# A change to a kernel

A Trainium2 kernel in raw Bass. Each change is traced through the code before it is run; then its result is given, and at the end why.

## The inputs

The reference program's inputs, by name, type and shape:

~~~text
x: float32 [4, 512, 128]
ctx_1024: float32 [4, 32, 128]
mask_BxS2_bk0: bool [4, 32]
mask_BxSxS2_if1: int32 [4, 512, 32]
g_xattn: float32 [4]
g_ffn: float32 [4]
L0_xattn_Wq: float32 [128, 128]
L0_xattn_bq: float32 [128]
L0_xattn_Wk: float32 [128, 128]
L0_xattn_bk: float32 [128]
L0_xattn_Wv: float32 [128, 128]
L0_xattn_bv: float32 [128]
L0_xattn_Wo: float32 [128, 128]
L0_xattn_bo: float32 [128]
L0_ffn_weight: float32 [128, 128]
L0_ffn_bias: float32 [128]
L0_ffn_delta_w: float32 [128, 4]
L0_ffn_delta_act: float32 [1]
L1_xattn_Wq: float32 [128, 128]
L1_xattn_bq: float32 [128]
L1_xattn_Wk: float32 [128, 128]
L1_xattn_bk: float32 [128]
L1_xattn_Wv: float32 [128, 128]
L1_xattn_bv: float32 [128]
L1_xattn_Wo: float32 [128, 128]
L1_xattn_bo: float32 [128]
L1_ffn_Wr: float32 [128, 8]
L1_ffn_br: float32 [8]
L1_ffn_W1: float32 [8, 128, 512]
L1_ffn_b1: float32 [8, 512]
L1_ffn_g1: float32 [8, 512]
L1_ffn_be1: float32 [8, 512]
L1_ffn_W2: float32 [8, 512, 128]
L1_ffn_b2: float32 [8, 128]
L1_ffn_g2: float32 [8, 128]
L1_ffn_be2: float32 [8, 128]
L2_xattn_ln1_g: float32 [128]
L2_xattn_ln1_b: float32 [128]
L2_xattn_ln2_g: float32 [128]
L2_xattn_ln2_b: float32 [128]
L2_xattn_Wq: float32 [128, 1024]
L2_xattn_Wkv: float32 [128, 2048]
L2_xattn_Wo: float32 [1024, 128]
L2_ffn_w_ln1: float32 [128]
L2_ffn_Wq: float32 [128, 1024]
L2_ffn_Wkva: float32 [128, 48]
L2_ffn_Wkvb: float32 [16, 512]
L2_ffn_Wo: float32 [1024, 128]
L2_ffn_w_ln2: float32 [128]
L2_ffn_Wgate: float32 [128, 8]
L2_ffn_expert_bias: float32 [8]
L2_ffn_Wg: float32 [8, 128, 64]
L2_ffn_Wu: float32 [8, 128, 64]
L2_ffn_Wd: float32 [8, 64, 128]
L2_ffn_sWg: float32 [1, 128, 64]
L2_ffn_sWu: float32 [1, 128, 64]
L2_ffn_sWd: float32 [1, 64, 128]
L3_xattn_rms_scale: float32 [128]
L3_xattn_q_w: float32 [4, 128, 32]
L3_xattn_kv_w: float32 [2, 1, 128, 32]
L3_xattn_out_w: float32 [4, 32, 128]
L3_ffn_gate_w: float32 [64, 128]
L3_ffn_gate_bias: float32 [64]
L3_ffn_eg_w: float32 [64, 64, 128]
L3_ffn_eu_w: float32 [64, 64, 128]
L3_ffn_ed_w: float32 [64, 128, 64]
L3_ffn_sg_w: float32 [128, 128]
L3_ffn_su_w: float32 [128, 128]
L3_ffn_sd_w: float32 [128, 128]
~~~

## The kernel

This version passes the check below. Parts that the changes do not touch are left out, as marked.

~~~python
import concourse.bass as bass
from concourse import mybir
from collections import namedtuple
from contextlib import ExitStack
import numpy as np
FP32 = mybir.dt.float32
BF16 = mybir.dt.bfloat16
I32 = mybir.dt.int32
ALU = mybir.AluOpType
ACT = mybir.ActivationFunctionType
AX = mybir.AxisListType
P = 128
B, S, D = 4, 512, 128
T = S // P
K = 32
# ... lines 16 to 19 left out
H1, HD1 = 16, 8
H2, HD2 = 16, 64
PAIRS = H2 * HD2 // P
# ... lines 23 to 35 left out
def record(**fields):
    return namedtuple("Record", fields)(**fields)
def flamingo_kernel(nc, a, at, early_at, out):
    with ExitStack() as ctx:
        sem_sets = ({}, {})
        def sems(parity, *names):
            for n in names:
                if n not in sem_sets[parity]:
                    sem_sets[parity][n] = ctx.enter_context(nc.semaphore(f"{n}_{'even' if parity == 0 else 'odd'}"))
            return record(**{n: sem_sets[parity][n] for n in names})
        def clear_set(sp, parity):
            for q in sem_sets[parity].values():
# ... lines 48 to 53 left out
        def bank(i, n=1):
            return psum[:, 512 * i:512 * (i + n)]
        def chained(eng, sem, start=0):
            count = [start]
            def link(instruction):
                count[0] += 1
                instruction.then_inc(sem, 1)
                eng.wait_ge(sem, count[0])
# ... lines 62 to 74 left out
        region_a = sb("region_a", [P, 5 * H2 * HD2 + PAIRS * NK2])
        region_b = sb("region_b", [P, PAIRS * S])
        region_c = sb("region_c", [P, T * H2 * HD2])
# ... lines 78 to 84 left out
        hmask1, hmask3 = resident("hmask1", H1), resident("hmask3", H3)
# ... lines 86 to 95 left out
        wq2, wkv2, wo2 = resident("wq2", H2 * HD2), resident("wkv2", 2 * H2 * HD2), resident("wo2", PAIRS, D)
# ... lines 97 to 106 left out
        mq2, mqt2 = early("mq2", H2, HD2), early("mqt2", 4, D)
# ... lines 108 to 122 left out
        mqa = sb("mqa", [P, H2, 64])
        mqb = sb("mqb", [P, H2, 64])
# ... lines 125 to 149 left out
        kblk1 = sb("kblk1", [P, H1, K])
# ... lines 151 to 163 left out
        qt = part(region_b, 0, [P, S])
        big = part(region_c, 0, [P, T, 512])
        probs = part(region_c, T * 512, [P, T, 512])
        pt = sb("pt", [P, 2, 512])
        red = sb("red", [P, T * H1])
        red2 = sb("red2", [P, T * H1])
        qtt = part(region_b, 0, [P, PAIRS, S])
        ktt = part(region_a, 5 * H2 * HD2, [P, PAIRS, NK2])
        kvt = sb("kvt", [P, NK2])
        vtok = part(region_a, 0, [P, 5, H2 * HD2])
        aot = part(region_c, 0, [P, PAIRS, S])
        mask1 = part(pt[:, 0, :], 0, [P, T, K]).bitcast(I32)
        psb = sb("psb", [P, 3, NK2])
        ptb = sb("ptb", [P, 2, 5, P])
        nmax = sb("nmax", [P, T * H2])
        psum_of = sb("psum_of", [P, T * H2])
        rinv = sb("rinv", [P, T * H2])
        latv = sb("latv", [P, T, 2 * LAT])
        qpad = sb("qpad", [P, 2, S])
# ... lines 183 to 199 left out
        gate_t = pt[0:E8, 0, :]
        def over(ap, axis, shape):
            return ap.unsqueeze(axis).broadcast_to(shape)
        def fp4_quantise(link, xb, groups, exp2_d, work, amax, scale):
            n = xb.shape[1]
            wide = [P, n, 32]
            w = record(a=work[0], b=work[1])
            link(nc.vector.tensor_reduce(amax, xb, AX.X, ALU.max, apply_absolute_value=True))
# ... lines 208 to 211 left out
            link(nc.vector.reciprocal(amax, scale))
            link(nc.vector.tensor_tensor(w.a, xb, over(amax, 2, wide), ALU.mult))
# ... lines 214 to 216 left out
            link(nc.vector.tensor_tensor(w.a, w.a, w.b, ALU.add))
            link(nc.vector.tensor_tensor(w.a, w.a, w.b, ALU.subtract))
            return nc.vector.tensor_tensor(w.a, w.a, over(scale, 2, wide), ALU.mult)
        b1_parts = part(region_c, 2048, [E8, 3, F1 // 2]).bitcast(BF16)
        w2_gained = nc.dram_tensor("w2_gained", (P, E8 * FC, D), FP32, kind="Internal").ap()
        s = sems(0, "zeroed", "loaded", "act", "dve", "pool", "pe", "rows", "wq_ready", "w2_scaled")
        big_r = big[:, 0, 0:P].rearrange("p (g k) -> p g k", k=32)
        big_r2 = big[:, 1, 0:P].rearrange("p (g k) -> p g k", k=32)
        with nc.Block() as block:
# ... lines 226 to 228 left out
            def _(sp):
                sp.dma_start(region_b[:, :], a["early"]).then_inc(s.loaded, 16)
                for j in range(6):
                    lo, hi = third * j, (third * (j + 1) if j < 5 else a["weights"].shape[1])
                    sp.dma_start(weights[:, lo:hi], a["weights"][:, lo:hi]).then_inc(s.loaded, 16)
# ... lines 234 to 243 left out
            def _(act):
# ... lines 245 to 256 left out
                link(nc.scalar.activation(mqa[:, :, 32:48],
                                          bank(0)[:, 0:256].rearrange("p (h l) -> p h l", l=LAT),
                                          ACT.Copy, scale=rtmp[:, 0:1]))
                act.wait_ge(s.pe, 2)
                link(nc.scalar.activation(mvo[:, :, :], bank(1).rearrange("p (c d) -> p c d", c=4),
                                          ACT.Copy))
                act.wait_ge(s.wq_ready, 2)
                link(nc.scalar.activation(wqt0[:, :], bank(2)[:, 0:P], ACT.Copy))
# ... lines 265 to 305 left out
            def _(dve):
# ... lines 307 to 311 left out
                nc.vector.memset(qpad[:, :, :], 0.0)
# ... lines 313 to 317 left out
                link(fp4_quantise(link, fw0[:, :, :], 4, exp2_w[:, :], (big_r, big_r2), red[:, 0:4], red2[:, 0:4]))
                nc.vector.tensor_scalar(scale3[:, :], rs3[:, :], 1.0, None, ALU.add).then_inc(s.wq_ready, 1)
# ... lines 320 to 342 left out
                nc.vector.tensor_tensor(bias2[:, :], psum[:, 4 * 512:6 * 512], b2, ALU.add)
                nc.vector.tensor_tensor(w2[:, :, :], w2[:, :, :], over(g1[:, :], 2, [P, E8 * FC, D]),
# ... lines 345 to 351 left out
        NORM = ("stat", "mv", "rstd", "xn", "xt", "xnt")
# ... lines 353 to 358 left out
        def norm_rstd(pool, s, second_eps=None):
            pool.wait_ge(s.mv, T)
            link = chained(pool, s.rstd)
            if second_eps is None:
                link(nc.gpsimd.tensor_scalar(rtmp[:, :], mv[:, :, 1], LN_EPS, None, ALU.add))
                nc.gpsimd.tensor_tensor(rstd[:, :], rtmp[:, :], neg_half[:, :], ALU.pow).then_inc(s.rstd, 1)
                return
            link(nc.gpsimd.tensor_scalar(rtmp[:, :], mv[:, :, 1], 1.0 + second_eps, second_eps * LN_EPS,
                                         ALU.mult, ALU.add))
            nc.gpsimd.tensor_tensor(rstd2[:, :], rtmp[:, :], neg_half[:, :], ALU.pow).then_inc(s.rstd, 1)
        def norm_apply(dve, s, steps, scale, dst, sem):
            dve.wait_ge(s.rstd, steps)
            for t in range(T):
                nc.vector.tensor_scalar(dst[:, t, :], x[:, t, :], mv[:, t, 0:1], scale[:, t:t + 1],
                                        ALU.subtract, ALU.mult).then_inc(sem, 1)
        def transpose_tokens(pe, s, src, dst):
            for t in range(T):
                pe.wait_ge(s.xn, t + 1)
                mm = nc.tensor.transpose(dst[:, P * t:P * (t + 1)], src[:, t, :], ident[:, :])
            mm.then_inc(s.xt, 1)
        def softmax_vector(dve, link, s, psum_view, cap, g, j=0, stage=None):
            sc = big[:, j, 0:g * K].rearrange("p (g k) -> p g k", k=K)
            ex = probs[:, j, 0:g * K].rearrange("p (g k) -> p g k", k=K)
            mx, rs = red[:, g * j:g * j + g], red2[:, g * j:g * j + g]
            if stage in (None, 0):
# ... lines 384 to 389 stand in the diff
                link(nc.vector.reciprocal(rs, mx))
                nc.vector.tensor_tensor(ex, ex, over(rs, 2, [P, g, K]), ALU.mult).then_inc(s.p, 1)
        def softmax_exp(act, s, g, j=0):
            act.wait_ge(s.shifted, j + 1)
            nc.scalar.activation(probs[:, j, 0:g * K], big[:, j, 0:g * K], ACT.Exp).then_inc(s.exp, 1)
        def top2_vector(dve, link, s, logits, bias):
            l8, e8, c8 = lg[:, :, 0:8], lge[:, :, 0:8], comb[:, :, 0:8]
            wide = [P, T, 8]
            link(nc.vector.tensor_tensor(l8, logits, over(bias[:, :], 1, wide), ALU.add))
            for t in range(T):
                mm = nc.vector.max(m8[:, t, :], lg[:, t, 0:8])
            link(mm)
            nc.vector.tensor_tensor(e8, l8, m8[:, :, 0:1].broadcast_to(wide), ALU.subtract).then_inc(s.gshift, 1)
            link(nc.vector.tensor_tensor(c8, l8, m8[:, :, 1:2].broadcast_to(wide), ALU.is_ge))
            dve.wait_ge(s.gexp, 1)
            link(nc.vector.tensor_tensor(c8, c8, e8, ALU.mult))
            link(nc.vector.tensor_reduce(gsum[:, :], c8, AX.X, ALU.add))
            link(nc.vector.reciprocal(gsum[:, :], gsum[:, :]))
            nc.vector.tensor_tensor(c8, c8, over(gsum[:, :], 2, wide), ALU.mult).then_inc(s.comb, 1)
# ... lines 409 to 415 stand in the diff
        f2 = sems(1, *NORM, "pq", "cosm", "sinm", "rot", "lat", "latv", "vq", "s", "mx", "ex", "tp", "pev", "cev", "o", "ri", "on", "qp", "pn", "y", "y1")
        e2 = sems(0, *NORM, "logits", "gshift", "gexp", "comb", "g", "silu", "hu", "hc", "ht", "hts", "y", "dve", "x")
        a3 = sems(1, *NORM, "q", "cosm", "sinm", "qt", "sc", "shifted", "exp", "p", "pt", "pts", "y", "dve")
        e3 = sems(0, *NORM, "logits", "sig", "comb", "g", "silu", "hu", "hc", "ht", "hts", "y", "dve", "x", "stored")
        def context_block(b):
            s = c0
            with nc.Block() as block:
                @block.sync
                def _(sp):
                    clear_set(sp, 0)
# ... lines 426 to 458 left out
                def _(act):
# ... lines 460 to 464 left out
                    nc.scalar.activation(ctx_nt[:, :], bank(3)[:, 0:K], ACT.Copy).then_inc(s.cact, 1)
# ... lines 466 to 468 left out
                    nc.scalar.activation(vt3[:, :], bank(6)[:, 0:K], ACT.Copy).then_inc(s.cact, 1)
                    act.wait_ge(s.vo, 2)
                    nc.scalar.activation(vo1[:, :, :], bank(2).rearrange("p (c d) -> p c d", c=4), ACT.Copy)
                    act.wait_ge(s.vo, 3)
                    nc.scalar.activation(vo3[:, :], bank(4)[:, 0:P], ACT.Copy).then_inc(s.cact, 1)
                @block.gpsimd
                def _(pool):
# ... lines 476 to 478 left out
                    link(nc.gpsimd.tensor_tensor(hr[0:K, 0, 0:1], hr[0:K, 0, 0:1], mv[0:K, 0, 1:2], ALU.add))
                    link(nc.gpsimd.tensor_scalar(hr[0:K, 0, 0:1], hr[0:K, 0, 0:1], 1e-6, None, ALU.add))
                    link(nc.gpsimd.tensor_scalar(hr[0:K, 0, 1:2], mv[0:K, 0, 1:2], LN_EPS, None, ALU.add))
                    link(nc.gpsimd.tensor_tensor(hr[0:K, 1, 0:2], hr[0:K, 0, 0:2], neg_half[0:K, 0:2], ALU.pow))
                    pool.wait_ge(s.kv, 4)
                    for dst, src in ((kblk1, kt1), (vblk1, vt1)):
                        nc.gpsimd.tensor_tensor(dst[:, :, :], over(src[:, :], 1, [P, H1, K]),
                                                over(hmask1[:, :], 2, [P, H1, K]), ALU.mult).then_inc(s.blk, 1)
                    pool.wait_ge(s.cact, 2)
                    pool.wait_ge(s.kvx, 1)
                    for dst, src in ((kblk3, kt3[:, 0, :]), (vblk3, vt3[:, :])):
                        nc.gpsimd.tensor_tensor(dst[:, :, :], over(src, 1, [P, H3, K]),
                                                over(hmask3[:, :], 2, [P, H3, K]), ALU.mult).then_inc(s.blk, 1)
                @block.vector
                def _(dve):
# ... lines 494 to 498 left out
                    for cap, fill in ((cap0, ATTN_FILL), (cap3, GEMMA_FILL)):
                        link(nc.vector.tensor_copy(cap[:, :], mask0[:, :]))
                        link(nc.vector.tensor_scalar(captmp[:, 0, :], cap[:, :], -fill, fill, ALU.mult, ALU.add))
                        link(nc.vector.scalar_tensor_tensor(out=cap[:, :], in0=cap[:, :], scalar=BIG,
                                                            in1=captmp[:, 0, :], op0=ALU.mult, op1=ALU.add))
                    link(nc.vector.tensor_scalar(cap1[:, :, :], mask1[:, :, :], 0.0, None, ALU.not_equal))
                    link(nc.vector.tensor_scalar(captmp[:, :, :], cap1[:, :, :], -ATTN_FILL, ATTN_FILL, ALU.mult, ALU.add))
                    link(nc.vector.scalar_tensor_tensor(out=cap1[:, :, :], in0=cap1[:, :, :], scalar=BIG,
                                                        in1=captmp[:, :, :], op0=ALU.mult, op1=ALU.add))
# ... lines 508 to 512 left out
                    nc.vector.tensor_tensor(vo0[:, :], bank(1)[0:K, 0:D], bo0[0:K, :], ALU.add)
# ... lines 514 to 516 left out
                    nc.vector.tensor_tensor(kt3[:, 0, :], kt3[:, 0, :], kt3[:, 1, :], ALU.add).then_inc(s.kvx, 1)
        def small_attention(s, layer, rstd_eps, heads, scale):
            width = heads * K
            cap = cap0 if layer == 0 else cap3
            g = T * heads
            with nc.Block() as block:
# ... lines 523 to 533 left out
                def _(dve):
# ... lines 535 to 537 left out
                    if layer == 3:
                        dve.wait_ge(s.q, 2)
                        nc.vector.tensor_tensor(qt[:, :], bank(1), cosq3[:, :], ALU.mult).then_inc(s.cosm, 1)
                        nc.vector.tensor_tensor(pt[:, 0, :], bank(2), sinq3[:, :], ALU.mult).then_inc(s.cosm, 1)
                        dve.wait_ge(s.cosm, 2)
                        nc.vector.tensor_tensor(qt[:, :], qt[:, :], pt[:, 0, :], ALU.add).then_inc(s.qt, 1)
                    dve.wait_ge(s.sc, 1)
                    softmax_vector(dve, link, s, bank(3)[:, 0:T * width].rearrange("p (g k) -> p g k", k=K),
                                   over(cap[:, :], 1, [P, g, K]), g)
                    dve.wait_ge(s.y, 1)
                    nc.vector.scalar_tensor_tensor(out=x[:, :, :], in0=bank(5).rearrange("p (t d) -> p t d", t=T),
                                                   scalar=gate[:, 0, layer:layer + 1], in1=x[:, :, :],
                                                   op0=ALU.mult, op1=ALU.add)
                @block.scalar
                def _(act):
                    act.wait_ge(s.xt, 1)
                    nc.scalar.activation(xnt[:, :], bank(0), ACT.Copy).then_inc(s.xnt, 1)
                    if layer == 0:
                        act.wait_ge(s.q, 1)
                        nc.scalar.activation(qt[:, :], bank(1), ACT.Identity, bias=wq0s[:, 0:1],
                                             scale=scale).then_inc(s.qt, 1)
                    softmax_exp(act, s, g)
                    act.wait_ge(s.pt, 1)
                    nc.scalar.activation(pt[0:width, 0, :], bank(4)[0:width, :], ACT.Copy).then_inc(s.pts, 1)
                @block.tensor
                def _(pe):
# ... lines 564 to 571 left out
                    pe.wait_ge(s.qt, 1)
                    keys = kt0[:, :] if layer == 0 else kblk3[:, :, :].rearrange("p h k -> p (h k)")
                    for t in range(T):
                        mm = nc.tensor.matmul(bank(3)[:, width * t:width * (t + 1)], qt[:, P * t:P * (t + 1)],
                                              keys, start=True, stop=True)
                    mm.then_inc(s.sc, 1)
                    pe.wait_ge(s.p, 1)
                    for t in range(T):
                        mm = nc.tensor.transpose(bank(4)[0:width, P * t:P * (t + 1)],
                                                 probs[:, 0, width * t:width * (t + 1)], ident[:, :])
                    mm.then_inc(s.pt, 1)
                    pe.wait_ge(s.pts, 1)
                    vo = vo0 if layer == 0 else vo3
                    for t in range(T):
                        mm = nc.tensor.matmul(bank(5)[:, P * t:P * (t + 1)], pt[0:width, 0, P * t:P * (t + 1)],
                                              vo[:, :], start=True, stop=True)
                    mm.then_inc(s.y, 1)
        def fp4_block():
            s = f0
            with nc.Block() as block:
# ... lines 592 to 598 left out
                def _(dve):
# ... lines 600 to 606 left out
                    fp4_quantise(link, blocks_of, 16, exp2_a[:, 0:1].broadcast_to([P, 16]), (q, tmp),
                                 red[:, 0:16], red2[:, 0:16]).then_inc(s.xn, T)
                    dve.wait_ge(s.y, 1)
                    link(nc.vector.tensor_tensor(acc[:, :, :], bank(1).rearrange("p (t d) -> p t d", t=T),
                                                 over(fb0[:, :], 1, [P, T, D]), ALU.add))
                    nc.vector.scalar_tensor_tensor(out=x[:, :, :], in0=acc[:, :, :], scalar=gate[:, 1, 0:1],
                                                   in1=x[:, :, :], op0=ALU.mult, op1=ALU.add)
                @block.scalar
                def _(act):
                    act.wait_ge(s.xt, 1)
                    nc.scalar.activation(xnt[:, :], bank(0), ACT.Copy).then_inc(s.xnt, 1)
                @block.tensor
                def _(pe):
                    transpose_tokens(pe, s, xn, bank(0))
                    pe.wait_ge(s.xnt, 1)
                    for t in range(T):
                        mm = nc.tensor.matmul(bank(1)[:, P * t:P * (t + 1)], xnt[:, P * t:P * (t + 1)], wqt0[:, :],
                                              start=True, stop=True)
# ... lines 625 to 630 stand in the diff
                    clear_set(sp, 1)
# ... lines 632 to 637 stand in the diff
                    norm_stats(dve, s, x)
                    norm_apply(dve, s, 2, rstd, xn, s.xn)
# ... lines 640 to 648 stand in the diff
                                                 over(bo1[:, :], 1, [P, T, D]), ALU.add))
                    nc.vector.scalar_tensor_tensor(out=x[:, :, :], in0=acc[:, :, :], scalar=gate[:, 0, 1:2],
                                                   in1=x[:, :, :], op0=ALU.mult, op1=ALU.add)
                @block.scalar
                def _(act):
                    act.wait_ge(s.xt, 1)
                    nc.scalar.activation(xnt[:, :], bank(0), ACT.Copy).then_inc(s.xnt, 1)
                    act.wait_ge(s.q, 1)
                    nc.scalar.activation(qt[:, :], bank(1), ACT.Identity, bias=bq1s[:, 0:1],
                                         scale=float(HD1) ** -0.5).then_inc(s.qt, 1)
                    def copy(t):
                        act.wait_ge(s.pt, t + 1)
                        if t >= 2:
                            act.wait_ge(s.y, t - 1)
                        nc.scalar.activation(pt[:, t % 2, :], bank(4 + t % 2), ACT.Copy).then_inc(s.pts, 1)
                    for t in range(T):
                        softmax_exp(act, s, H1, t)
                        if t >= 1:
                            copy(t - 1)
                    copy(T - 1)
                @block.tensor
                def _(pe):
                    transpose_tokens(pe, s, xn, bank(0))
                    pe.wait_ge(s.xnt, 1)
# ... lines 673 to 686 stand in the diff
                        for c in range(4):
# ... lines 688 to 700 stand in the diff
            with nc.Block() as block:
                @block.sync
                def _(sp):
                    clear_set(sp, 0)
                    sp.wait_ge(experts_1, 32)
                @block.gpsimd
                def _(pool):
                    norm_rstd(pool, s)
                    link = chained(pool, s.pool)
                    def hidden(i):
                        pool.wait_ge(s.hmv, i + 1)
                        link(nc.gpsimd.tensor_scalar(hr[:, i % 2, 0:1], hmv[:, i % 2, 1:2], LN_EPS, None, ALU.add))
# ... lines 713 to 716 left out
                    def rows_scale(e):
                        pool.wait_ge(s.ymv, T * (e + 1))
                        link(nc.gpsimd.tensor_scalar(rtmp[:, :], mv[:, :, 1], LN_EPS, None, ALU.add))
                        link(nc.gpsimd.tensor_tensor(rtmp[:, :], rtmp[:, :], neg_half[:, :], ALU.pow))
                        nc.gpsimd.tensor_tensor(rstd2[:, :], rtmp[:, :], comb[:, :, e], ALU.mult).then_inc(s.yrstd, 1)
                    def rows_gain(e):
                        pool.wait_ge(s.yn, T * (e + 1))
                        y = ysb[:, e % 2, :, :]
                        nc.gpsimd.tensor_tensor(y, y, over(g2[:, D * e:D * e + D], 1, [P, T, D]),
                                                ALU.mult).then_inc(s.ygain, 1)
                    def rows_add(e):
# ... lines 728 to 730 left out
                        nc.gpsimd.tensor_tensor(acc[:, :, :], acc[:, :, :], ysb[:, e % 2, :, :],
                                                ALU.add).then_inc(s.acc, 1)
                    for i in range(n_items + 7):
                        if i < n_items:
                            hidden(i)
                        for lag, stage in ((4, rows_scale), (5, rows_gain), (6, rows_add)):
                            if i >= T + lag and (i - lag) % T == 0:
                                stage((i - lag) // T - 1)
                @block.scalar
                def _(act):
                    act.wait_ge(s.xt, 1)
                    nc.scalar.activation(xnt[:, :], bank(0), ACT.Copy).then_inc(s.xnt, 1)
# ... lines 743 to 749 left out
                    def copy_hidden(i):
# ... lines 751 to 753 left out
                        nc.scalar.activation(htb[:, i % 2, :], bank(3 + i % 2), ACT.Copy).then_inc(s.hts, 1)
# ... lines 755 to 759 left out
                    for i in range(n_items + 4):
                        if i == 2:
                            act.wait_ge(s.gt, 1)
                            nc.scalar.activation(gate_t, bank(7)[0:E8, :], ACT.Copy).then_inc(s.gts, 1)
# ... lines 764 to 770 left out
                def _(dve):
# ... lines 772 to 787 left out
                    def rows_bias(e):
# ... lines 789 to 791 left out
                        nc.vector.tensor_tensor(ysb[:, e % 2, :, :], bank(5 + e % 2).rearrange("p (t d) -> p t d", t=T),
                                                over(bias2[:, D * e:D * e + D], 1, [P, T, D]), ALU.add).then_inc(s.yb, 1)
# ... lines 794 to 807 left out
                    for i in range(n_items + 6):
# ... lines 809 to 815 left out
                        for lag, stage in ((3, rows_bias), (4, rows_stats), (5, rows_norm)):
                            if i >= T + lag and (i - lag) % T == 0:
                                stage((i - lag) // T - 1)
                    dve.wait_ge(s.acc, E8)
                    nc.vector.scalar_tensor_tensor(out=x[:, :, :], in0=acc[:, :, :], scalar=gate[:, 1, 1:2],
                                                   in1=x[:, :, :], op0=ALU.mult, op1=ALU.add)
                @block.tensor
                def _(pe):
# ... lines 824 to 847 left out
                    def turn(i):
                        pe.wait_ge(s.hn, i + 1)
                        if i >= 2:
                            pe.wait_ge(s.hts, i - 1)
                        for c in range(FC):
                            mm = nc.tensor.transpose(bank(3 + i % 2)[:, P * c:P * (c + 1)],
                                                     hn[:, i % 2, P * c:P * (c + 1)], ident[:, :])
                        mm.then_inc(s.ht, 1)
# ... lines 856 to 867 left out
                    for i in range(n_items + 3):
# ... lines 869 to 872 left out
                        if 2 <= i <= n_items + 1:
                            turn(i - 2)
                        if i >= 3:
                            down(i - 3)
        def attend(s, spec):
            n_items = H2 * T
            per = P // spec.vw
            groups = H2 // per
            def s_bank(i):
                return psum[:, 1024 * (i % 2):1024 * (i % 2) + 1024]
            def t_bank(i):
                return bank(4 + i % 2)
            o_bank, c_bank = bank(6), bank(7)
            def keys(i):
                return spec.keys(i % T)
# ... lines 888 to 899 stand in the diff
                def scores(i):
                    h, t, n = i // T, i % T, keys(i)
                    if i >= 2:
                        pe.wait_ge(s.ex, i - 1)
                    if t == 0:
                        pe.wait_ge(s.qp, h + 1)
                    q = qpad[:, h % 2, P * t:P * (t + 1)]
                    mm = nc.tensor.matmul(s_bank(i)[:, 0:min(n, 512)], q, spec.kt(h, 0, min(n, 512)),
                                          start=True, stop=True)
                    if spec.causal:
                        mm = nc.tensor.matmul(s_bank(i)[:, n - P:n], ident_h[:, :], causal_h[:, :],
                                              start=False, stop=True, skip_group_check=True)
                    if n > 512:
                        mm = nc.tensor.matmul(s_bank(i)[:, 512:n], q, spec.kt(h, 512, n), start=True, stop=True)
                    mm.then_inc(s.s, 1)
                def turn(i):
                    pe.wait_ge(s.pn, i + 1)
                    if i >= 2:
                        pe.wait_ge(s.pev, i - 1)
                    for k in range(min(keys(i), 512) // P):
                        mm = nc.tensor.transpose(t_bank(i)[:, P * k:P * (k + 1)], psb[:, i % 3, P * k:P * (k + 1)],
                                                 ident[:, :])
                    if keys(i) > 512:
                        if i >= 1:
                            pe.wait_ge(s.cev, i)
                        mm = nc.tensor.transpose(c_bank[0:K, 0:P], psb[:, i % 3, 512:512 + K], ident[:, :])
                    mm.then_inc(s.tp, 1)
                def values(i):
                    h, t = i // T, i % T
                    pe.wait_ge(s.pev, i + 1)
                    if keys(i) > 512:
                        pe.wait_ge(s.cev, i + 1)
                    if i % (per * T) == 0 and i > 0:
                        pe.wait_ge(s.on, i // (per * T))
                    if i == 0:
                        spec.values_ready(pe)
                    lo = spec.vw * (h % per)
                    n_k = (keys(i) + P - 1) // P
                    for k in range(n_k):
                        mm = nc.tensor.matmul(o_bank[lo:lo + spec.vw, P * t:P * (t + 1)], spec.v(h, k),
                                              ptb[:, i % 2, k, :], start=(k == 0), stop=(k == n_k - 1))
                    mm.then_inc(s.o, 1)
                for i in range(n_items + 3):
                    if i < n_items:
                        scores(i)
                    if 2 <= i < n_items + 2:
                        turn(i - 2)
                    if i >= 3:
                        values(i - 3)
# ... lines 949 to 954 left out
            def vector(dve):
                def row_max(i):
                    dve.wait_ge(s.s, i + 1)
                    nc.vector.tensor_reduce(nmax[:, i:i + 1], s_bank(i)[:, 0:keys(i)], AX.X, ALU.max,
                                            negate=True).then_inc(s.mx, 1)
                def normalise(i):
                    dve.wait_ge(s.ex, i + 1)
                    nc.vector.reciprocal(rinv[:, i:i + 1], psum_of[:, i:i + 1]).then_inc(s.ri, 1)
# ... lines 963 to 977 left out
            def scalar(act):
                def exps(i):
                    n = keys(i)
                    act.wait_ge(s.mx, i + 1)
                    if i >= 3:
                        act.wait_ge(s.tp, i - 2)
                    nc.scalar.activation(psb[:, i % 3, 0:n], s_bank(i)[:, 0:n], ACT.Exp, bias=nmax[:, i:i + 1],
                                         accum_out=psum_of[:, i:i + 1]).then_inc(s.ex, 1)
                def copy_tiles(i):
# ... lines 987 to 989 left out
                        act.wait_ge(s.o, i - 1)
                    nc.scalar.activation(ptb[:, i % 2, 0:n // P, :], t_bank(i)[:, 0:n].rearrange("p (k q) -> p k q", q=P),
                                         ACT.Copy).then_inc(s.pev, 1)
                def copy_heads(i):
                    act.wait_ge(s.o, i + 1)
                    nc.scalar.activation(aot[:, i // (per * T), :], o_bank, ACT.Copy).then_inc(s.on, 1)
                for i in range(n_items + 3):
                    if i < n_items:
                        exps(i)
                    if 2 <= i < n_items + 2:
# ... lines 1000 to 1006 stand in the diff
            @block.vector
            def _(dve):
                nc.vector.tensor_copy(ident_h[:, :], ident[:, :])
                nc.vector.tensor_copy(causal_h[:, :], causal[:, :])
        def attention_2():
            s = a2
            spec = record(
                vw=HD2, causal=False, wo=wo2,
                keys=lambda t: NK2,
                kt=lambda h, lo, hi: ktt[:, h // 2, lo:hi],
                v=lambda h, k: vtok[:, k, HD2 * h:HD2 * (h + 1)],
                queries_ready=lambda pool, h: pool.wait_ge(s.ev_act, h // 2 + 1),
                values_ready=lambda pe: pe.wait_ge(s.vq, 10))
            heads = attend(s, spec)
            jobs = []
            for c in range(PAIRS):
                jobs.append(("q", c, 0, S))
                jobs.append(("k", c, 0, S))
            jobs_kc = PAIRS
            with nc.Block() as block:
# ... lines 1027 to 1030 left out
                def _(pool):
# ... lines 1032 to 1035 left out
                    heads.gpsimd(pool)
                @block.tensor
                def _(pe):
                    transpose_tokens(pe, s, xn, bank(7))
                    pe.wait_ge(s.xnt, 1)
                    for c in range(PAIRS):
# ... lines 1042 to 1044 left out
                    for n, (kind, c, lo, hi) in enumerate(jobs):
                        w = wq2 if kind == "q" else wkv2
                        if n >= 4:
                            pe.wait_ge(s.ev_act, n // 2 - 1) if n % 2 == 0 else pe.wait_ge(s.ev_dve, n // 2)
                        nc.tensor.matmul(bank(n % 4), w[:, P * c:P * (c + 1)], kvt[:, 0:S], start=True,
                                         stop=True).then_inc(s.pq, 1)
                    for n in range(10):
# ... lines 1052 to 1055 left out
                        nc.tensor.matmul(bank(4 + n % 2)[0:rows, :], kvt[:, P * k:P * k + rows],
                                         wkv2[:, H2 * HD2 + 512 * half:H2 * HD2 + 512 * (half + 1)],
                                         start=True, stop=True).then_inc(s.pq, 1)
                    pe.wait_ge(s.ev_act, PAIRS)
                    pe.wait_ge(s.ev_dve, PAIRS + 1)
                    pe.wait_ge(s.vq, 10)
                    heads.tensor(pe)
                @block.scalar
                def _(act):
                    act.wait_ge(s.xt, 1)
                    nc.scalar.activation(kvt[:, 0:S], bank(7), ACT.Identity, bias=lb2[:, 0:1],
                                         scale=lg2[:, 0:1]).then_inc(s.xnt, 1)
                    for c in range(PAIRS):
# ... lines 1069 to 1074 stand in the diff
                        act.wait_ge(s.pq, 2 + 2 * PAIRS + n)
                        if n == 8:
                            act.wait_ge(s.zero, 1)
                        nc.scalar.activation(vtok[0:rows, k, 512 * half:512 * (half + 1)], bank(4 + n % 2)[0:rows, :],
                                             ACT.Copy).then_inc(s.vq, 1)
                    heads.scalar(act)
                @block.vector
                def _(dve):
                    norm_stats(dve, s, x)
                    norm_apply(dve, s, 2, rstd2, xn, s.xn)
                    dve.wait_ge(s.pq, 1)
                    nc.vector.tensor_copy(ktt[:, :, S:NK2], bank(6)[:, 0:K * PAIRS].rearrange("p (c k) -> p c k", k=K)).then_inc(s.ev_dve, 1)
                    for c in range(PAIRS):
                        dve.wait_ge(s.pq, 3 + 2 * c)
                        nc.vector.tensor_copy(ktt[:, c, 0:S], bank((2 * c + 1) % 4)).then_inc(s.ev_dve, 1)
                    heads.vector(dve)
                    dve.wait_ge(s.y, 1)
                    nc.vector.scalar_tensor_tensor(out=x[:, :, :], in0=bank(0).rearrange("p (t d) -> p t d", t=T),
                                                   scalar=gate[:, 0, 2:3], in1=x[:, :, :], op0=ALU.mult, op1=ALU.add)
        def attention_2f():
            s = f2
            spec = record(
                vw=2 * LAT, causal=True, wo=mvo,
                keys=lambda t: P * (t + 1),
                kt=lambda h, lo, hi: ktt[:, 0, lo:hi],
                v=lambda h, k: latv[:, k, :],
                queries_ready=lambda pool, h: pool.wait_ge(s.rot, h // 2 + 2),
                values_ready=lambda pe: pe.wait_ge(s.latv, 1))
            heads = attend(s, spec)
            with nc.Block() as block:
# ... lines 1105 to 1108 left out
                def _(pool):
                    norm_rstd(pool, s, LN_EPS)
                    pool.wait_ge(s.rstd, 2)
                    nc.gpsimd.tensor_scalar(rtmp[:, :], mv[:, :, 1], LN_EPS, None, ALU.add).then_inc(s.rstd, 1)
                    pool.wait_ge(s.rstd, 3)
                    nc.gpsimd.tensor_tensor(rstd[:, :], rtmp[:, :], neg_half[:, :], ALU.pow).then_inc(s.rstd, 1)
                    for n in range(PAIRS + 1):
                        pool.wait_ge(s.sinm, n + 1)
                        pool.wait_ge(s.cosm, n + 1)
                        dst = ktt[:, 0, 0:S] if n == 0 else qtt[:, n - 1, :]
                        nc.gpsimd.tensor_tensor(dst, dst, pt[:, n % 2, :], ALU.add).then_inc(s.rot, 1)
                    pool.wait_ge(s.rot, PAIRS + 1)
                    heads.gpsimd(pool)
                @block.tensor
                def _(pe):
                    transpose_tokens(pe, s, xn, bank(7))
                    pe.wait_ge(s.xnt, 1)
                    for n in range(PAIRS + 1):
                        if n >= 2:
                            pe.wait_ge(s.cosm, n - 1)
                            pe.wait_ge(s.sinm, n - 1)
                        wa, wb = (mka, mkb) if n == 0 else (mqa, mqb)
                        c = max(n - 1, 0)
                        for j, w in enumerate((wa, wb)):
                            mm = nc.tensor.matmul(bank(2 * (n % 2) + j), w[:, 2 * c:2 * c + 2, :].rearrange("p h k -> p (h k)"),
                                                  xnt[:, :], start=True, stop=True)
                        mm.then_inc(s.pq, 1)
                    for t in range(T):
# ... lines 1137 to 1143 stand in the diff
                    act.wait_ge(s.xt, 1)
                    nc.scalar.activation(xnt[:, :], bank(7), ACT.Copy).then_inc(s.xnt, 1)
# ... lines 1146 to 1151 stand in the diff
                    norm_stats(dve, s, x)
                    norm_apply(dve, s, 2, rstd2, xn, s.xn)
                    for n in range(PAIRS + 1):
                        dve.wait_ge(s.pq, n + 1)
                        dst = ktt[:, 0, 0:S] if n == 0 else qtt[:, n - 1, :]
                        if n >= 2:
                            dve.wait_ge(s.rot, n - 1)
                        nc.vector.tensor_tensor(dst, bank(2 * (n % 2)), cos2[:, :], ALU.mult).then_inc(s.cosm, 1)
                        nc.vector.tensor_tensor(pt[:, n % 2, :], bank(2 * (n % 2) + 1), sin2[:, :], ALU.mult).then_inc(s.sinm, 1)
                    heads.vector(dve)
                    dve.wait_ge(s.rstd, 4)
# ... lines 1163 to 1167 left out
                    nc.vector.tensor_tensor(y1[:, :, :], xn[:, :, :], bank(0).rearrange("p (t d) -> p t d", t=T),
                                            ALU.add).then_inc(s.y1, 1)
                    dve.wait_ge(s.y1, T + 1)
                    nc.vector.scalar_tensor_tensor(out=x[:, :, :], in0=y1[:, :, :], scalar=gate[:, 1, 2:3],
                                                   in1=x[:, :, :], op0=ALU.mult, op1=ALU.add)
        def swiglu_items(s, items, layer):
            n_items = len(items)
            def tensor(pe):
# ... lines 1176 to 1186 left out
                def turn(i):
                    it = items[i]
                    pe.wait_ge(s.hc, i + 1)
                    if i >= 2:
                        pe.wait_ge(s.hts, i - 1)
                    for c in range((it.w + P - 1) // P):
                        w = min(P, it.w - P * c)
                        mm = nc.tensor.transpose(bank(4 + i % 2)[0:w, P * c:P * (c + 1)],
                                                 hn[:, i % 2, P * c:P * c + w], ident[:, :])
                    mm.then_inc(s.ht, 1)
# ... lines 1197 to 1205 left out
                for i in range(n_items + 3):
                    if i < n_items:
                        up(i)
                    if 2 <= i <= n_items + 1:
                        turn(i - 2)
                    if i >= 3:
                        down(i - 3)
            def scalar(act):
# ... lines 1214 to 1219 left out
                def copy(i):
# ... lines 1221 to 1226 left out
                    nc.scalar.activation(htb[0:rows, i % 2, 0:cols], bank(4 + i % 2)[0:rows, 0:cols],
                                         ACT.Copy).then_inc(s.hts, 1)
# ... lines 1229 to 1246 left out
            def gpsimd(pool):
                for i, it in enumerate(items):
# ... lines 1249 to 1257 left out
                    nc.gpsimd.tensor_tensor(hn[:, i % 2, :].rearrange("p (e k) -> p e k", k=64),
                                            ysb[:, i % 2, :, :].rearrange("p t (e k) -> p (t e) k", k=64),
                                            over(it.gate, 2, [P, n_e, 64]), ALU.mult).then_inc(s.hc, 1)
            return record(tensor=tensor, vector=vector, scalar=scalar, gpsimd=gpsimd)
        def moe_2():
            s = e2
            items = []
            for t in range(T):
                items.append(record(t=t, shared=True, w=64, up=(sgu2[:, :, :].rearrange("p a k -> p (a k)"),),
                                             down=[sd2[:, :]], first=True, last=False, gate=None))
                items.append(record(t=t, shared=False, w=512, gate=comb[:, t, 0:8],
# ... lines 1269 to 1271 left out
            with nc.Block() as block:
# ... lines 1273 to 1277 left out
                def _(pool):
# ... lines 1279 to 1281 left out
                    link(nc.gpsimd.tensor_tensor(rtmp[:, :], rtmp[:, :], mv[:, :, 1], ALU.add))
                    link(nc.gpsimd.tensor_scalar(rtmp[:, :], rtmp[:, :], LN_EPS, None, ALU.add))
# ... lines 1284 to 1286 left out
                def _(dve):
# ... lines 1288 to 1297 left out
                    nc.vector.scalar_tensor_tensor(out=x[:, :, :], in0=bank(7).rearrange("p (t d) -> p t d", t=T),
                                                   scalar=gate[:, 1, 2:3], in1=x[:, :, :], op0=ALU.mult, op1=ALU.add)
                @block.scalar
                def _(act):
                    act.wait_ge(s.xt, 1)
                    nc.scalar.activation(xnt[:, :], bank(7), ACT.Copy).then_inc(s.xnt, 1)
# ... lines 1304 to 1315 left out
        def moe_3(b):
            s = e3
            items = []
            for t in range(T):
                items.append(record(t=t, shared=True, w=SH3, up=(sgu3[:, :, :].rearrange("p a k -> p (a k)"),),
                                             down=[sd3[:, :]], first=True, last=False, gate=None))
                for c in range(CH3):
                    items.append(record(t=t, shared=False, w=512, gate=comb[:, t, 8 * c:8 * c + 8],
# ... lines 1324 to 1327 left out
            with nc.Block() as block:
# ... lines 1329 to 1333 left out
                def _(dve):
# ... lines 1335 to 1338 left out
                    link(nc.vector.tensor_tensor(lg[:, :, :], lge[:, :, :], over(gb3[:, :], 1, [P, T, E3]), ALU.add))
                    link(nc.vector.tensor_reduce(gmask[:, :, :], lg[:, :, :].rearrange("p t (g k) -> p t g k", k=GRP),
                                                 AX.X, ALU.max))
# ... lines 1342 to 1346 left out
                    link(nc.vector.tensor_tensor(lg[:, :, :].rearrange("p t (g k) -> p (t g) k", k=GRP),
                                                 lg[:, :, :].rearrange("p t (g k) -> p (t g) k", k=GRP),
                                                 over(gmask[:, :, :].rearrange("p t g -> p (t g)"), 2, [P, T * 8, GRP]),
# ... lines 1350 to 1356 left out
                    link(nc.vector.tensor_reduce(gsum[:, :], comb[:, :, :], AX.X, ALU.add))
                    link(nc.vector.tensor_scalar(gsum[:, :], gsum[:, :], 1e-8, None, ALU.add))
                    link(nc.vector.reciprocal(gsum[:, :], gsum[:, :]))
                    nc.vector.tensor_tensor(comb[:, :, :], comb[:, :, :], over(gsum[:, :], 2, [P, T, E3]),
# ... lines 1361 to 1363 left out
                    nc.vector.scalar_tensor_tensor(out=x[:, :, :], in0=bank(7).rearrange("p (t d) -> p t d", t=T),
                                                   scalar=gate[:, 1, 3:4], in1=x[:, :, :], op0=ALU.mult,
                                                   op1=ALU.add).then_inc(s.x, 1)
                @block.scalar
                def _(act):
                    act.wait_ge(s.xt, 1)
                    nc.scalar.activation(xnt[:, :], bank(7), ACT.Copy).then_inc(s.xnt, 1)
# ... lines 1371 to 1404 left out
def kernel(**inputs):
# ... lines 1406 to 1437 left out
    weights, at = packed({
# ... lines 1439 to 1443 left out
        "hmask1": (rows[:, None] // HD1 == np.arange(H1)[None, :]).astype(f32),
# ... lines 1445 to 1456 left out
        "wq2": l2["xattn_Wq"], "wkv2": l2["xattn_Wkv"], "wo2": l2["xattn_Wo"].reshape(PAIRS, P, D).transpose(1, 0, 2),
# ... lines 1458 to 1475 left out
    }, PAIRS * S)
# ... lines 1477 to 1495 left out
~~~

## The check

Each version is built for the chip and then run in the instruction-level simulator with its race detector on. The run must end, and the outputs must be finite and agree with the reference within bounds. A version can fail by a data race, a semaphore race, a deadlock, NaN or inf, wrong values, a read of memory that it has not written, or a refusal by the build. The simulator fills memory that was never written with NaN and refuses most reads of bytes that still belong to an earlier tile.

## Change 1, to the kernel above

~~~diff
--- before.py
+++ after.py
@@ -384,6 +384,10 @@
                 link(nc.vector.tensor_tensor(sc, psum_view, cap, ALU.min))
                 link(nc.vector.tensor_reduce(mx, sc, AX.X, ALU.max))
                 nc.vector.tensor_tensor(sc, sc, over(mx, 2, [P, g, K]), ALU.subtract).then_inc(s.shifted, 1)
+            if stage == 2:
+                dve.wait_ge(s.exp, j + 1)
+                link(nc.vector.tensor_reduce(mx, ex, AX.X, ALU.add))
+                nc.vector.reciprocal(rs, mx).then_inc(s.rsum, 1)
             if stage in (None, 1):
                 dve.wait_ge(s.exp, j + 1)
                 link(nc.vector.tensor_reduce(mx, ex, AX.X, ALU.add))
@@ -409,7 +413,7 @@
         c0 = sems(1, "loaded", "proj", "kv", "blk", "vo", "cstat", "cn", "ct", "cact", "cdve", "cpool", "cap", "capchain", "kvx")
         a0 = sems(0, *NORM, "q", "qt", "sc", "shifted", "exp", "p", "pt", "pts", "y", "dve")
         f0 = sems(1, *NORM, "quant", "dve", "y")
-        a1 = sems(0, *NORM, "q", "qt", "sc", "shifted", "exp", "p", "pt", "pts", "y", "dve")
+        a1 = sems(0, *NORM, "rsum", "q", "qt", "sc", "shifted", "exp", "p", "pt", "pts", "y", "dve")
         f1 = sems(1, *NORM, "ygain", "logits", "gshift", "gexp", "comb", "gt", "gts", "h", "relu", "hstat", "hmv", "hrstd",
                   "hn", "ht", "hts", "y", "yb", "yrelu", "ystat", "ymv", "yrstd", "yn", "yg", "acc", "be", "dve", "pool")
         a2 = sems(0, *NORM, "pq", "ev_act", "ev_dve", "vq", "s", "mx", "ex", "tp", "pev", "cev", "o", "ri", "on", "qp", "pn", "zero", "y")
@@ -625,6 +629,8 @@
                     mm.then_inc(s.y, 1)
         def attention_1():
             s = a1
+            def sc_bank(t):
+                return bank((2, 3, 7, 0)[t])
             with nc.Block() as block:
                 @block.sync
                 def _(sp):
@@ -632,6 +638,11 @@
                 @block.gpsimd
                 def _(pool):
                     norm_rstd(pool, s)
+                    for t in range(T - 1):
+                        pool.wait_ge(s.rsum, t + 1)
+                        ex = probs[:, t, :].rearrange("p (g k) -> p g k", k=K)
+                        nc.gpsimd.tensor_tensor(ex, ex, over(red2[:, H1 * t:H1 * (t + 1)], 2, [P, H1, K]),
+                                                ALU.mult).then_inc(s.p, 1)
                 @block.vector
                 def _(dve):
                     link = chained(dve, s.dve)
@@ -640,9 +651,11 @@
                     for step in range(T + 1):
                         if step < T:
                             dve.wait_ge(s.sc, step + 1)
-                            softmax_vector(dve, link, s, bank(2 + step % 2).rearrange("p (g k) -> p g k", k=K),
+                            softmax_vector(dve, link, s, sc_bank(step).rearrange("p (g k) -> p g k", k=K),
                                            over(cap1[:, step, :], 1, [P, H1, K]), H1, step, 0)
-                        if step >= 1:
+                        if 1 <= step < T:
+                            softmax_vector(dve, link, s, None, None, H1, step - 1, 2)
+                        if step == T:
                             softmax_vector(dve, link, s, None, None, H1, step - 1, 1)
                     dve.wait_ge(s.y, T)
                     link(nc.vector.tensor_tensor(acc[:, :, :], bank(6).rearrange("p (t d) -> p t d", t=T),
@@ -673,14 +686,10 @@
                     nc.tensor.matmul(bank(1), wq1[:, :], xnt[:, :], start=True, stop=True).then_inc(s.q, 1)
                     pe.wait_ge(s.qt, 1)
                     def scores(t):
-                        if t >= 2:
-                            pe.wait_ge(s.shifted, t - 1)
-                        nc.tensor.matmul(bank(2 + t % 2), qt[:, P * t:P * (t + 1)],
+                        nc.tensor.matmul(sc_bank(t), qt[:, P * t:P * (t + 1)],
                                          kblk1[:, :, :].rearrange("p h k -> p (h k)"), start=True,
                                          stop=True).then_inc(s.sc, 1)
-                    scores(0)
-                    scores(1)
-                    for t in range(T):
+                    def turn(t):
                         pe.wait_ge(s.p, t + 1)
                         if t >= 2:
                             pe.wait_ge(s.pts, t - 1)
@@ -688,13 +697,19 @@
                             mm = nc.tensor.transpose(bank(4 + t % 2)[:, P * c:P * (c + 1)],
                                                      probs[:, t, P * c:P * (c + 1)], ident[:, :])
                         mm.then_inc(s.pt, 1)
-                        if t + 2 < T:
-                            scores(t + 2)
+                    def values(t):
                         pe.wait_ge(s.pts, t + 1)
                         for c in range(4):
                             mm = nc.tensor.matmul(bank(6)[:, P * t:P * (t + 1)], pt[:, t % 2, P * c:P * (c + 1)],
                                                   vo1[:, c, :], start=(c == 0), stop=(c == 3))
                         mm.then_inc(s.y, 1)
+                    for t in range(T):
+                        scores(t)
+                    for t in range(T + 1):
+                        if t < T:
+                            turn(t)
+                        if t >= 1:
+                            values(t - 1)
         def moe_1():
             s = f1
             n_items = E8 * T
@@ -888,12 +903,10 @@
             def group_end(i):
                 return (i + 1) % (per * T) == 0
             def gpsimd(pool):
-                for h in range(H2):
+                for h in range(2, H2):
                     spec.queries_ready(pool, h)
-                    if h >= 1:
-                        pool.wait_ge(s.qp, h)
-                    if h >= 2:
-                        pool.wait_ge(s.s, T * (h - 1))
+                    pool.wait_ge(s.qp, h)
+                    pool.wait_ge(s.s, T * (h - 1))
                     lo = 64 * (h % 2)
                     nc.gpsimd.tensor_copy(qpad[lo:lo + 64, h % 2, :], qtt[lo:lo + 64, h // 2, :]).then_inc(s.qp, 1)
             def tensor(pe):
@@ -1000,7 +1013,11 @@
                         copy_tiles(i - 2)
                     if i >= 3 and group_end(i - 3):
                         copy_heads(i - 3)
-            return record(tensor=tensor, vector=vector, scalar=scalar, gpsimd=gpsimd)
+            def first_queries(act):
+                for h in range(2):
+                    lo = 64 * h
+                    nc.scalar.activation(qpad[lo:lo + 64, h, :], qtt[lo:lo + 64, 0, :], ACT.Copy).then_inc(s.qp, 1)
+            return record(tensor=tensor, vector=vector, scalar=scalar, gpsimd=gpsimd, first_queries=first_queries)
         ident_h = sb("ident_h", [P, P], BF16)
         causal_h = sb("causal_h", [P, P], BF16)
         with nc.Block() as block:
@@ -1069,6 +1086,9 @@
                         act.wait_ge(s.pq, 2 + 2 * c)
                         nc.scalar.activation(qtt[:, c, :], bank((2 * c) % 4), ACT.Copy,
                                              scale=float(HD2) ** -0.5).then_inc(s.ev_act, 1)
+                        if c == 1:
+                            act.wait_ge(s.ev_act, 1)
+                            heads.first_queries(act)
                     for n in range(10):
                         k, half = n // 2, n % 2
                         rows = P if k < 4 else K
@@ -1137,7 +1157,8 @@
                         mm = nc.tensor.matmul(bank(6)[:, LAT * t:LAT * (t + 1)], xnt[:, P * t:P * (t + 1)],
                                               mka[:, 0, 32:48], start=True, stop=True)
                     mm.then_inc(s.lat, 1)
-                    pe.wait_ge(s.rot, PAIRS + 1)
+                    pe.wait_ge(s.cosm, PAIRS + 1)
+                    pe.wait_ge(s.sinm, PAIRS + 1)
                     heads.tensor(pe)
                 @block.scalar
                 def _(act):
@@ -1146,6 +1167,8 @@
                     act.wait_ge(s.lat, 1)
                     nc.scalar.activation(latv[:, :, 0:LAT], bank(6)[:, 0:LAT * T].rearrange("p (t l) -> p t l", l=LAT),
                                          ACT.Copy).then_inc(s.latv, 1)
+                    act.wait_ge(s.rot, 2)
+                    heads.first_queries(act)
                     heads.scalar(act)
                 @block.vector
                 def _(dve):
~~~

### Trace

1. Hunks in order.
   - `softmax_vector` gains stage 2: the row sum goes into `red`, the reciprocal into `red2`, and `s.rsum` is incremented.
   - `a1` gains semaphore `rsum`.
   - `attention_1` gains `sc_bank`: banks 2, 3, 7, 0.
   - Pool in `attention_1` multiplies `probs[:, t]` by `red2` for t = 0..2 and increments `s.p`.
   - DVE uses stage 2 at steps 1..3 and stage 1 at step 4.
   - PE issues all four `scores` first, without the `s.shifted` wait, then `turn` and `values` skewed by one.
   - `attend.gpsimd` starts at h = 2. ACT's `first_queries` writes both `qpad` slots and increments `s.qp` twice.
   - `attention_2` calls `first_queries` at c == 1.
   - `attention_2f`: PE waits on `cosm` and `sinm` in place of `rot`, and ACT waits for `rot` 2 and then calls `first_queries`.

2. Score banks. Does `scores(3)` into bank 0 meet ACT's read of bank 0? ACT copies bank 0 to `xnt` with `.then_inc(s.xnt, 1)`, and PE passes `pe.wait_ge(s.xnt, 1)` before the projection. Bank 7 has no other printed user in this block. The removed wait protected reuse of banks 2 and 3. Each of the four tiles now has its own bank, so nothing is reused. DVE reads `sc_bank(step)` after `s.sc` reaches step + 1, with the same mapping.

3. Transposed tiles. PE order is turn0, turn1, values0, turn2, values1, turn3, values2, values3. turn2 writes bank 4 after `pts` >= 1, and turn3 writes bank 5 after `pts` >= 2. ACT's copy(2) overwrites `pt[:, 0]` after `y` >= 1, which is values0 complete. copy(3) needs `y` >= 2, which values1 gives. These buffers are covered.

4. Can the block stall? ACT order is exp0, exp1, copy0, exp2, copy1, exp3, copy2, copy3. copy0 needs turn0, which needs `p` >= 1, then Pool t=0, then `rsum` 1, then DVE step 1 waiting `exp` 1. copy1 needs turn1, then `p` >= 2, then `rsum` 2 from DVE step 2 and `exp` 2. DVE step 3 waits `exp` 3, issued after copy0. Step 4 waits `exp` 4, issued after copy1. There is no cycle.

5. Stage 2 on DVE. `link(tensor_reduce(mx, ex...))` is waited before `reciprocal(rs, mx)`, which increments `rsum`. Pool reads `red2[:, H1*t:H1*(t+1)]` after `rsum` >= t+1, and only DVE increments `rsum`. The slices differ per t, so later steps leave them alone. The operands are SBUF, legal for Pool: [P, 16, 32] with a broadcast [P, 16]. The sum has finished reading `ex` before Pool overwrites it.

6. Who increments `s.p`? Pool does for t = 0, 1, 2 (`ALU.mult).then_inc(s.p, 1)`), and DVE does for j = 3 through stage 1 (`nc.vector.tensor_tensor(ex, ex, ...).then_inc(s.p, 1)`). PE waits `pe.wait_ge(s.p, t + 1)`. Is DVE's increment always the fourth?
   - What DVE's last multiply requires: `exp` >= 4, its own reduce and reciprocal. exp3 follows copy1 on ACT, and copy1 waited `pt` >= 2, so turn1 and `p` >= 2 had been reached. At that point DVE's increment cannot have happened, so those two are Pool's t = 0 and t = 1. The waits for 1 and 2 are unambiguous.
   - Pool's t = 2 multiply starts after `rsum` 3, given by DVE step 3. DVE then enters step 4 and waits only on `exp` and its own chain. Neither DVE nor exp3 waits for Pool's t = 2. `shifted` 4 comes from DVE step 3's stage 0, before `rsum` 3, and all score matmuls were issued early.
   - So after `p` = 2, both Pool t = 2 and DVE j = 3 are outstanding with no order between them. Either may make 3.

7. Consequence: turn(2) waits `s.p` >= 3 and then transposes `probs[:, 2, ...]`. If DVE's increment arrives first, PE reads the tile while Pool is still multiplying it. The wait for 3 can be met by different increments whatever the timing of one run. The reverse order gives right numbers, and Pool has a head start of DVE's reduce and reciprocal, but that is timing and no wait enforces it. The Trainium skill describes the engines as independent streams that synchronise only through semaphores, so Pool and DVE have no mutual order here.

8. `qpad` in `attention_2`. At c == 1 ACT waits `ev_act` >= 1, incremented only by ACT after the c = 0 write of `qtt[:, 0]`. ACT writes partitions 0..63 of slot 0 and 64..127 of slot 1, the same halves Pool used, with input and output in the same partitions. Pool's h = 2 waits `qp` >= 2, so both ACT increments precede any Pool increment: `qp` has two incrementers but a forced handover. It then waits `s.s` >= 4 before overwriting slot 0, so head 0's scores are finished. The other halves rest on the printed `memset(qpad[:, :, :], 0.0)`.

9. `attention_2f`. Could PE read `ktt[:, 0]` before Pool's rotation now that the `rot` wait is gone? scores(0) waits `qp` >= 1, and ACT gave that after `rot` >= 2, with `rot` incremented only by Pool for n = 0 (`ktt`) and then n = 1 (`qtt[:, 0]`). The keys are therefore ordered transitively. Banks 0 to 3 are free because `cosm` and `sinm` reach PAIRS + 1 = 9 after DVE's last reads. Pool's heads h >= 2 follow its own `rot` 9 wait. Bank 6 is rewritten only after `latv`. ACT's wait for `rot` 2 depends on projections issued ahead of PE's wait, so there is no cycle.

10. Weighing. The new queries path closes through `qp` and `rot`. The shared `s.p` does not close: the ambiguity at value 3 is present on every schedule, whereas the actual overlap on `probs[:, 2]` is only possible and follows from the same wait. The forecast is that the race detector reports a semaphore race on `p` in `attention_1`. A data race on `probs` is the second candidate.

Verdict before the run: it fails with a semaphore race (chance of passing: 7 in 100).

### Result

The version failed with a semaphore race.

~~~text
SemaphoreRace: DVE (I-943) increments semaphore 136:p_even from 3 to 4 and is not ordered after PE (I-1005)'s wait for it >= 3, which can be met by Pool (I-882) (incremented it to 3) and also by this update: on hardware the wait may pass after either.
~~~

## Trying a fix

Step 6 found this fault. The DVE increment I-943 of `p_even` from 3 to 4 is the stage 1 multiply for j = 3, Pool's I-882 is its t = 2 multiply, and PE's I-1005 is the wait in `turn(2)`. DVE must wait for Pool's three increments before adding the fourth.

~~~diff
--- before.py
+++ after.py
@@ -657,4 +657,5 @@
                             softmax_vector(dve, link, s, None, None, H1, step - 1, 2)
                         if step == T:
+                            dve.wait_ge(s.p, T - 1)
                             softmax_vector(dve, link, s, None, None, H1, step - 1, 1)
                     dve.wait_ge(s.y, T)
~~~

With `dve.wait_ge(s.p, T - 1)`, DVE's increment comes after all three of Pool's, so only Pool can satisfy PE's waits for 1, 2 and 3. The wait for 4 needs DVE. Pool's third multiply needs only `rsum` 3, issued at DVE step 3, so no cycle arises. No count or buffer changes. The remaining risk is a later fault in the `qp` or `rot` handovers, which appear ordered. Chance of passing: 89 in 100.

The patched version passed the check.

The run confirms that no race is reported once DVE waits for `s.p` 3 in its last step; the patched version was not run on a chip. The fault is cured, with more order than it needs. The wait stands before `softmax_vector`, so the last tile's reduce and reciprocal, as well as its multiply, lose their overlap with Pool's third multiply. The rest of the change stays.

## Why change 1 failed

The message reports that PE's wait for 3 can be met by Pool's third increment and also by DVE's, which is not ordered after that wait. An increment that the wait does not count is safe if it is ordered after the wait, or after the increments that the wait counts. The patch supplies the second order. Before the change one queue, DVE's, made all four increments.

The result on a chip could be wrong. If DVE finished first, PE could transpose `probs[:, 2]` before Pool's multiply had completed. That order is not run.

The trace in hindsight. Step 6 decided it by finding value 3 open while 1 and 2 were pinned to Pool. Step 7's overlap on `probs[:, 2]` is a consequence of the same fault, and the order that the patched version adds closes it too. The doubts closed in steps 4, 8 and 9 (stalls in the skewed loop, the `qpad` handover, the dropped `rot` wait) concern lines that the patched version keeps, so its pass agrees with them in the simulator.

To carry over. When part of a loop's work moves to a second engine that increments the same semaphore, check for each wait that every increment it does not count is ordered after the wait, or after the increments that it counts. A wait that counts all the increments of both engines needs no order between them. Look hardest at the handover, where the last iteration stays on the old engine.
